# Conditioned layer: channel mix, LoRA linear, convolution, SiLU-gated MLP, residuals

A Trainium2 kernel in raw Bass, and a series of changes to it. Each change is traced through the code, then its result is given.

The kernel runs on SP, Pool, ACT, DVE and PE as five hand-written instruction streams that are ordered only by semaphores. Operands such as y, c, h and the weights wk, w12 and w3 are each split into a float32r high part, made by an ACT copy, and a low part, made by a DVE subtraction, and PE adds up three partial products in PSUM. A first phase walks 16 row tiles through the mix (`y_tile`), the linear layer with its LoRA term (`u_tile`, `z_group`, `u_lora`) and a residual. A second phase convolves 32 blocks over the eight PSUM banks, and a third runs eight gated steps (`gate_step`, `silu`, `hidden`) and the output product. Buffers are placed at hand-chosen SBUF offsets, and several semaphores start with a lead so that the first waits on a free buffer pass.

## The inputs

The reference program's inputs, by name, type and shape:

~~~text
x: float32 [32, 64, 1024]
cond_128: float32 [32, 128]
fside_S_0: float32 [64]
L0_cond_W0: float32 [128, 128]
L0_cond_b0: float32 [128]
L0_cond_W1: float32 [128, 128]
L0_cond_b1: float32 [128]
L0_cond_W2: float32 [128, 8]
L0_cond_b2: float32 [8]
L0_cond_weight: float32 [8, 64, 64, 1]
L0_cond_bias_k: float32 [8, 64]
L0_ffn_gate: float32 [8, 16]
L0_ffn_kernel: float32 [1024, 1024]
L0_ffn_bias: float32 [1024]
L0_ffn_lora_A: float32 [16, 32, 1024]
L0_ffn_lora_B: float32 [16, 1024, 32]
L0_ffn_lora_A_shared: float32 [32, 1024]
L0_ffn_lora_B_shared: float32 [1024, 32]
L1_cond_weight: float32 [64, 16, 9]
L1_cond_c_weight: float32 [64, 128]
L1_ffn_w12: float32 [2048, 1024]
L1_ffn_b12: float32 [2048]
L1_ffn_w3: float32 [1024, 1024]
L1_ffn_b3: float32 [1024]
~~~

## The kernel

This version passes the check below. Parts that the changes do not touch are left out, as marked.

~~~python
import numpy as np
import concourse.bass as bass
from concourse import mybir
from contextlib import ExitStack
F32 = mybir.dt.float32
F32R = mybir.dt.float32r
ALU = mybir.AluOpType
ACT = mybir.ActivationFunctionType
AX = mybir.AxisListType
P = 128
NB, NC, NL = 32, 64, 1024
ROWS = NB * NC
TILES = ROWS // P
KT = NL // P
HALF = 512
NE, ND = 8, 128
NG, ROWS_G = 8, ROWS // 8
TG = ROWS_G // P
NLORA, RANK = 16, 32
OC = 4
NPART = NC // OC
OCT, R8 = 4, 8
PH, BLK = 8, NL // 8
CG, GRP, TAPS = 16, 4, 9
PAD = TAPS // 2
RB = ROWS // HALF
NJ = NL // P
def layered_kernel(nc, x, cond, fside, c0_w0, c0_b0, c0_w1, c0_b1, c0_w2, c0_b2, c0_weight, c0_bias_k,
# ... lines 29 to 33 left out
    x1_dram = nc.dram_tensor("x1_scratch", [ROWS, NL], F32).ap()
    h_dram = nc.dram_tensor("h_scratch", [NJ, P, ROWS], F32).ap()
    lb_dram = nc.dram_tensor("lora_b_scratch", [NG + 1, 2, RANK, NL], F32).ap()
    bias_dram = nc.dram_tensor("bias_scratch", [2, ROWS], F32).ap()
    ctx = ExitStack()
    with ctx:
        BASE = -(-nc.sbuf_base // 64) * 64
        def at(name, shape, kb, dt=F32):
            return nc.alloc_sbuf_tensor_at(name, shape, dt, offset=BASE + int(kb * 1024))
        def sem(name):
            return ctx.enter_context(nc.semaphore(name))
        wk_hi = at("wk_hi", [P, KT, NL], 0, F32R)
        wk_lo = at("wk_lo", [P, KT, NL], 32, F32R)
        NA = (NG + 1) * RANK
# ... lines 48 to 83 left out
        def tiny(name, shape):
            k = next(small)
            for _ in range(-(-4 * int(np.prod(shape[1:])) // 32) - 1):
                next(small)
            return at(name, shape, k / 32)
# ... lines 89 to 117 left out
        ps = ctx.enter_context(nc.psum_tensor("ps", [P, 8 * HALF], F32))
        def bank(n, k=1):
            return ps[:, n * HALF:(n + k) * HALF]
# ... lines 121 to 138 left out
        lg_mm, nmax_made, exp_made = sem("lg_mm"), sem("nmax_made"), sem("exp_made")
        att_made, att_mm, att_taken = sem("att_made"), sem("att_mm"), sem("att_taken")
        part_mm, part_taken = sem("part_mm"), sem("part_taken")
        mix_mm, mix_made = sem("mix_mm"), sem("mix_made")
        bias_mm, bias_made = sem("bias_mm"), sem("bias_made")
        yb_stored, cb_stored, bias_loaded = sem("yb_stored"), sem("cb_stored"), sem("bias_loaded")
        c_bias_loaded = [sem(f"c_bias_loaded{s}") for s in range(2)]
        wpad_made, taps_mm, taps_made = sem("wpad_made"), sem("taps_mm"), sem("taps_made")
        las_mm, las_hi_made, las_lo_made = sem("las_mm"), sem("las_hi_made"), sem("las_lo_made")
        gate_made = sem("gate_made")
        lbs_turned, lbs_made = sem("lbs_turned"), sem("lbs_made")
        lb_hi_made = sem("lb_hi_made")
        ring_mm = sem("ring_mm")
# ... lines 152 to 186 left out
        N_RING = 8
        LA_BANKS, LB_BANKS = (4, 5, 6, 7), (4, 5, 7, 6)
        RAW_LBS, RAW_LB = KT, KT + 1
        RAW_LB_IN = {(RAW_LB + c) % 4: 16 * ((RAW_LB + c) // 4) + 64 for c in range(4)}
        LB_FIRST, LB_NEXT = 96, 48
        W12_USES = 2 * NJ
        def mix_result(a):
            v = ps[a * NC:(a + 1) * NC, 4 * HALF:].rearrange("p (o c t a) -> p a t c o", o=4 * OC, c=4, a=2)
            return v[:, a]
        def lb_result(n):
            return bank(LB_BANKS[n]).rearrange("p (c q b) -> p c q b", c=2, q=PH)
        def lb_part(hl, n):
            return (lb_c[hl][:, n // 2, :].rearrange("p (q c b) -> p c q b", c=4, q=PH)
                    [:, 2 * (n % 2):2 * (n % 2) + 2])
        block = ctx.enter_context(nc.Block())
        @block.sync
        def _(sp):
            def load_raw(n, src, rows=P):
                if n >= 4:
                    sp.wait_ge(raw_free, n - 3)
                sp.dma_start(raw[n % 4][0:rows, :], src).then_inc(raw_in[n % 4], 16)
            sp.dma_start(emb_s[:, :], cond).then_inc(cond_in, 16)
            sp.dma_start(w1_s[:, :], c0_w1).then_inc(mlp_in, 16)
# ... lines 210 to 216 left out
            for t in range(2):
                sp.dma_start(x_in[t][:, :], x_rows[t * P:(t + 1) * P, :]).then_inc(x_loaded[t], 16)
            def store_bias(n, src, stored):
                sp.wait_ge(bias_made, n + 1)
                sp.dma_start(bias_dram[n].rearrange("(b o) -> b o", o=NC), src[:, :]).then_inc(stored, 16)
            store_bias(0, yb_c, yb_stored)
            load_raw(0, f0_kernel[0:P, :])
            load_raw(1, f0_kernel[P:2 * P, :])
            sp.wait_ge(yb_stored, 16)
            sp.dma_start(y_bias[:, :], bias_dram[0].partition_broadcast(P)).then_inc(bias_loaded, 16)
            for k in range(2, 4):
                load_raw(k, f0_kernel[k * P:(k + 1) * P, :])
            store_bias(1, cb_c, cb_stored)
            for k in range(4, KT):
                load_raw(k, f0_kernel[k * P:(k + 1) * P, :])
            sp.wait_ge(taps_mm, 1)
            sp.dma_start(x_in[2][:, :], x_rows[2 * P:3 * P, :]).then_inc(x_loaded[2], 16)
            load_raw(RAW_LBS, lora_b_s.rearrange("(b o) r -> b (o r)", b=32), rows=32)
            lb_v = lora_b.rearrange("(a n) (c b q) r -> c a b n (q r)", n=4, c=4, b=32)
            for c in range(4):
                n = RAW_LB + c
                sp.wait_ge(raw_free, n - 3)
                for a in range(4):
                    sp.dma_start(raw[n % 4][32 * a:32 * a + 32, :].rearrange("b (n e) -> b n e", n=4),
                                 lb_v[c, a]).then_inc(raw_in[n % 4], 16)
            sp.wait_ge(lbs_made, 2)
            for hl in range(2):
                sp.dma_start(lb_dram[NG, hl], lbs_c[hl][:, :]).then_inc(lbs_stored, 16)
            sp.wait_ge(raw_free, RAW_LB + 4)
            sp.dma_start(x_in[3][:, :], x_rows[3 * P:4 * P, :]).then_inc(x_loaded[3], 16)
            lb_w = lb_dram[0:NG].rearrange("g h (k o r) n -> h o k g r n", k=2, o=2)
            for pair in range(2):
                sp.wait_ge(ring_taken, 4 + 2 * pair + 2)
                for hl in range(2):
                    for odd in range(2):
                        sp.dma_start(lb_w[hl, odd, pair], lb_c[hl][64 * odd:64 * odd + 64, pair, :]).then_inc(lb_stored, 16)
            def store_x1(t, s, made):
                sp.wait_ge(x1_made, made)
                sp.dma_start(x1_dram[ds(t * P, P), :], x1_t[s][:, :]).then_inc(x1_stored[s], 16)
            def load_lb(s, src, top):
                for n in range(2):
                    sp.dma_start(lb_1[s][top + n * RANK:top + (n + 1) * RANK, :].bitcast(F32),
                                 src[0:RANK, :]).then_inc(lb_loaded[s], 16)
                sp.dma_start(lb_2[s][top:top + 2 * RANK, :].bitcast(F32), src).then_inc(lb_loaded[s], 16)
            def group_lb(g):
                return lb_dram[ds(g, 1)].rearrange("a h r n -> (a h r) n")
            sp.wait_ge(lb_stored, 128)
            sp.wait_ge(lbs_stored, 32)
            for g in range(2):
                load_lb(g, group_lb(g), 0)
                load_lb(g, group_lb(NG), 2 * RANK)
            with sp.Fori(0, 3) as i:
                for k in range(4):
                    store_x1(i * 4 + k, k % 2, i * 4 + k + 3)
                    sp.dma_start(x_in[k][:, :], x_rows[ds((i * 4 + k + 4) * P, P), :]).then_inc(x_loaded[k], 16)
                    if k == 2:
                        sp.wait_ge(u_mm, i * 4 + 6)
                        load_lb(0, group_lb(i * 2 + 2), 0)
                sp.wait_ge(u_mm, i * 4 + 8)
                load_lb(1, group_lb(i * 2 + 3), 0)
            w12_v = w12.rearrange("(h m b j) l -> h j b m l", h=2, m=4, b=32, j=NJ)
            w3_v = w3.rearrange("(c m b) l -> c b m l", c=NJ, m=4, b=32)
            def load_w(s, src):
                for q in range(4):
                    dst = raw[s][32 * q:32 * q + 32, :].rearrange("b (m l) -> b m l", m=4)
                    sp.dma_start(dst, src(q)).then_inc(w_in[s], 16)
            def load_w12(j):
                for half in range(2):
                    if isinstance(j, int):
                        load_w(half, lambda q: w12_v[half, j, :, :, 256 * q:256 * q + 256])
                    else:
                        sp.wait_ge(w_free, j * 2 + half - 1)
                        load_w(half, lambda q: w12_v[half, ds(j, 1), :, :, 256 * q:256 * q + 256]
                               .rearrange("a b m l -> (a b) m l"))
            def load_w3(c):
                sp.wait_ge(w_free, W12_USES + c - 1)
                load_w(c % 2, lambda q: w3_v[c, :, :, 256 * q:256 * q + 256])
            x1_v = x1_dram.rearrange("(g c) e -> c g e", c=CG)
            def load_x8(cb, s):
                for p in range(PH):
                    q = (p + PAD) % PH
                    j0 = 1 if p >= PAD else 0
                    sp.dma_start(x8[s][q * CG:(q + 1) * CG, :, j0:j0 + BLK],
                                 x1_v[:, ds(cb * 4 * GRP, 4 * GRP), p * BLK:(p + 1) * BLK]).then_inc(x8_loaded[s], 16)
            store_x1(TILES - 4, 0, TILES - 1)
            store_x1(TILES - 3, 1, TILES)
            def load_c_bias(half):
                rows = slice(half * ROWS // 2, (half + 1) * ROWS // 2)
                sp.dma_start(c_bias[:, rows], bias_dram[1, rows].partition_broadcast(P)).then_inc(c_bias_loaded[half], 16)
# ... lines 306 to 323 left out
            def store_h(j, rb):
                sp.wait_ge(h_made, j * 4 + rb + 5)
                sp.dma_start(h_dram[ds(j, 1), :, rb * HALF:(rb + 1) * HALF].rearrange("a p r -> (a p) r"),
                             h_s[rb][:, :]).then_inc(h_stored[rb], 16)
# ... lines 328 to 331 left out
            def load_h(t, s):
                sp.dma_start(h_in[s][:, :, :], h_dram[:, :, ds(t * P, P)].rearrange("j p r -> p j r")).then_inc(h_loaded[s], 16)
            def load_x1(t, s):
                sp.dma_start(x1_in[s][:, :], x1_dram[ds(t * P, P), :]).then_inc(x1_loaded[s], 16)
# ... lines 336 to 356 left out
            def store_out(t, s, made, cols=slice(0, NL)):
                sp.wait_ge(out_made, made)
                sp.dma_start(out_rows[ds(t * P, P), cols], res[s][:, cols]).then_inc(out_stored[s], 16)
# ... lines 360 to 372 left out
        def _(pool):
# ... lines 374 to 386 left out
            for dst, src in ((cw_raw[:, :], c1_c_weight), (w9_raw[:, :, :], c1_weight),
                             (fside_s[:, :], fside.partition_broadcast(NB))):
                pool.dma_start(dst, src).then_inc(small_in, 16)
            def gather_la(g, s):
                for src, c0 in ((la_hi, 0), (la_lo, RANK)):
                    ins = pool.tensor_copy(la_g[s][:, :, c0:c0 + RANK], src[:, :, ds(g * RANK, RANK)].bitcast(F32))
                ins.then_inc(la_gathered, 1)
            pool.wait_ge(la_hi_made, 4)
            pool.wait_ge(ring_taken, 4)
            pool.wait_ge(las_hi_made, 1)
            pool.wait_ge(las_lo_made, 1)
            for s in range(2):
                for src, c0 in ((la_hi, 2 * RANK), (la_lo, 3 * RANK)):
                    pool.tensor_copy(la_g[s][:, :, c0:c0 + RANK], src[:, :, NG * RANK:].bitcast(F32))
                gather_la(s, s)
            fb_v = f_bias[:, :].rearrange("p (b q) -> p q b", q=PH)
            def x_plus_bias(slot, s):
                pool.tensor_tensor(x1_t[s][:, :].rearrange("p (q b) -> p q b", q=PH),
                                   x_in[slot][:, :].rearrange("p (b q) -> p q b", q=PH), fb_v, ALU.add).then_inc(xb_made, 1)
            pool.wait_ge(fbias_in, 16)
            pool.wait_ge(mix_made, 2)
            for t in range(2):
                pool.wait_ge(x_loaded[t], 16)
                x_plus_bias(t, t)
            with pool.Fori(0, 3) as i:
                for k in range(4):
                    if k in (0, 3):
                        g = i * 2 + (2 if k == 0 else 3)
                        pool.wait_ge(z_mm, i * 2 + (1 if k == 0 else 2))
                        gather_la(g, 0 if k == 0 else 1)
                    pool.wait_ge(x1_stored[k % 2], i * 32 + 16 * (k // 2 + 1))
                    pool.wait_ge(x_loaded[(k + 2) % 4], i * 16 + (16 if k < 2 else 32))
                    x_plus_bias((k + 2) % 4, k % 2)
            for t in range(TILES - 4, TILES - 2):
                pool.wait_ge(x1_stored[t % 2], 16 * (t // 2 + 1))
                pool.wait_ge(x_loaded[(t + 2) % 4], 16 * ((t + 2) // 4 + 1))
                x_plus_bias((t + 2) % 4, t % 2)
            pool.wait_ge(y_mm, 2 * TILES)
            pool.wait_ge(xb_made, TILES)
            for s in range(2):
                pool.memset(x8[s][0:P // 2, :, 0:1], 0.0)
                pool.memset(x8[s][P // 2:P, :, BLK:BLK + 1], 0.0).then_inc(pads_made, 1)
            pool.wait_ge(b3_in, 16)
            def residual(s, loaded, free):
                pool.wait_ge(x1_loaded[s], loaded)
                if free is not None:
                    pool.wait_ge(out_stored[s], free)
                pool.tensor_tensor(res[s][:, :].rearrange("p (b q) -> p q b", q=PH),
                                   x1_in[s][:, :].rearrange("p (q b) -> p q b", q=PH),
                                   b3_s[:, :].rearrange("p (b q) -> p q b", q=PH), ALU.add).then_inc(res_made, 1)
# ... lines 437 to 442 left out
        def _(act):
# ... lines 444 to 452 left out
            def la_hi_part(n):
                act.wait_ge(ring_mm, n + 1)
                act.activation(la_hi[:, 2 * n:2 * n + 2, 0:NG * RANK],
                               bank(LA_BANKS[n]).rearrange("p (a c) -> p a c", a=2), ACT.Copy).then_inc(la_hi_made, 1)
# ... lines 457 to 463 left out
            act.activation(ex[:, :], lg[:, :], ACT.Exp, bias=nmax[:, :], accum_out=esum[:, :]).then_inc(exp_made, 1)
            def wk_hi_part(k):
                act.wait_ge(raw_in[k % 4], 16 * (k // 4 + 1))
                act.activation(wk_hi[:, k, :].rearrange("p (q b) -> p q b", q=PH),
                               raw[k % 4][:, :].rearrange("p (b q) -> p q b", q=PH), ACT.Copy).then_inc(wk_hi_made, 1)
            act.wait_ge(mix_zeroed, 1)
            act.wait_ge(mix_mm, 4)
            act.activation(mix[NC:, :, NC:].rearrange("p t (c o) -> p t c o", c=4), mix_result(1), ACT.Copy).then_inc(mix_made, 1)
            act.wait_ge(las_mm, 1)
            act.wait_ge(setup_chain, 7)
            act.activation(la_hi[:, :, NG * RANK:], bank(1)[:, 256:512].rearrange("p (k r) -> p k r", r=RANK),
                           ACT.Copy).then_inc(las_hi_made, 1)
            def split_y(t, s, a):
                act.wait_ge(u_mm, t + 1)
                for h in range(2):
                    act.wait_ge(y_taken, t * 2 + h + 1)
                    act.activation(y_hi[s][:, a, 4 * h:4 * h + 4, :].rearrange("p k r -> p (k r)"),
                                   y_f[h][:, :], ACT.Copy).then_inc(y_hi_made, 1)
            wk_hi_part(0)
            split_y(0, 0, 0)
            la_hi_part(0)
            la_hi_part(1)
            split_y(1, 0, 1)
            la_hi_part(2)
            la_hi_part(3)
            for k in range(1, KT):
                wk_hi_part(k)
            with nc.allow_non_contiguous_dma(reason="a few columns of small arrays"):
                act.dma_start(f_bias[:, :], f0_bias.partition_broadcast(P)).then_inc(fbias_in, 16)
                act.dma_start(b12_s[:, :, :], b12.rearrange("(h p j) -> p h j", h=2, j=NJ)).then_inc(b12_in, 16)
            act.wait_ge(lbs_turned, 1)
            act.activation(lbs_c[0][:, :].bitcast(F32R), lbs_t[:, :], ACT.Copy).then_inc(lbs_made, 1)
            act.wait_ge(lbs_stored, 32)
            for n in range(4):
                act.wait_ge(ring_mm, 4 + n + 1)
                act.activation(lb_part(0, n).bitcast(F32R), lb_result(n), ACT.Copy).then_inc(lb_hi_made, 1)
            with act.Fori(0, 3) as i:
                for k in range(2, 6):
                    split_y(i * 4 + k, (k // 2) % 2, k % 2)
            for k in range(2, 4):
                split_y(TILES - 4 + k, 1, k % 2)
            def w12_hi_part(j, s, first=False):
                for half in range(2):
                    act.wait_ge(turned, j * 2 + half + 1)
                    if half == 0 and not first:
                        act.wait_ge(g2_mm, j * 4)
                    act.activation(w12_hi[s][:, half, :, :].rearrange("p q m -> p (q m)"), w_t[half][:, :],
                                   ACT.Copy).then_inc(w_hi_made, 1)
            w12_hi_part(0, 0, True)
            with act.Fori(0, 4) as i:
                for k in range(8):
                    act.wait_ge(c_taken, i * 8 + k + 9)
                    act.activation(c_hi[:, ds(i, 1), :, k * NC:(k + 1) * NC].rearrange("p a q (g o) -> p (a q) g o", g=GRP),
                                   c_f[k % 4][:, :].rearrange("p (g q o) -> p q g o", g=GRP, q=PH),
                                   ACT.Copy).then_inc(c_hi_made, 1)
            def silu(j, rb):
                if rb == 0:
                    act.wait_ge(silu_made, j * 4 + 1)
                    act.activation(b1_j[:, :], b12_s[:, 0, ds(j, 1)], ACT.Copy).then_inc(b1_made, 1)
                    act.wait_ge(b1_made, j + 1)
                act.wait_ge(g1_mm, j * 4 + rb + 1)
                act.wait_ge(h_made, j * 4 + rb + 3)
                act.activation(silu_s[rb % 2][:, :], bank(2 * rb), ACT.Silu, bias=b1_j[:, :]).then_inc(silu_made, 1)
            def w3_hi_part(c):
                half, col = c // 4, (c % 4) * P
                act.wait_ge(turned, W12_USES + c + 1)
                act.activation(w3_hi[half][:, :, col:col + P], w_t[c % 2][:, :].rearrange("p (j n) -> p j n", j=NJ),
                               ACT.Copy).then_inc(w_hi_made, 1)
            act.wait_ge(conv_mm, NB)
            act.wait_ge(b12_in, 16)
            with act.Fori(0, 3) as i:
                for k in range(2):
                    j = i * 2 + k
                    silu(j, 0)
                    w12_hi_part(i * 2 + k + 1, 1 - k)
# ... lines 539 to 549 left out
            w3_hi_part(3)
            def h_hi_part(t, s, loaded):
                act.wait_ge(h_loaded[s], loaded)
                act.wait_ge(o_mm, t * 2 + 2)
                act.activation(h_hi[s][:, :, :], h_in[s][:, :, :], ACT.Copy).then_inc(h_hi_made, 1)
            h_hi_part(0, 0, 16)
            silu(7, 2)
# ... lines 557 to 565 left out
        def _(dve):
            steps = [0]
            def link(ins):
                steps[0] += 1
                ins.then_inc(setup_chain, 1)
                dve.wait_ge(setup_chain, steps[0])
# ... lines 572 to 586 left out
            def la_lo_part(n):
                dve.wait_ge(la_hi_made, n + 1)
                dve.tensor_tensor(la_lo[:, 2 * n:2 * n + 2, 0:NG * RANK], bank(LA_BANKS[n]).rearrange("p (a c) -> p a c", a=2),
                                  la_hi[:, 2 * n:2 * n + 2, 0:NG * RANK], ALU.subtract).then_inc(ring_taken, 1)
            def wk_lo_part(k):
                dve.wait_ge(wk_hi_made, k + 1)
                dve.tensor_tensor(wk_lo[:, k, :].rearrange("p (q b) -> p q b", q=PH),
                                  raw[k % 4][:, :].rearrange("p (b q) -> p q b", q=PH),
                                  wk_hi[:, k, :].rearrange("p (q b) -> p q b", q=PH), ALU.subtract).then_inc(wk_lo_made, 1)
                dve.wait_ge(wk_lo_made, k + 1)
                dve.sem_inc(raw_free, 1)
# ... lines 598 to 608 left out
            dve.wait_ge(bias_mm, 1)
            dve.tensor_copy(yb_c[:, :], bank(0)[0:NB, 256:256 + NC]).then_inc(bias_made, 1)
            for q in range(4):
                dve.wait_ge(part_mm, q + 1)
# ... lines 613 to 622 left out
            dve.tensor_copy(wpad[:, 8:8 + TAPS, :], w9_raw[:, :, :].rearrange("o c k -> o k c")).then_inc(wpad_made, 1)
            dve.wait_ge(bias_mm, 2)
            dve.tensor_tensor(cb_c[:, :], bank(0)[0:NB, 320:320 + NC], fside_s[:, :], ALU.add).then_inc(bias_made, 1)
            dve.wait_ge(las_hi_made, 1)
            dve.tensor_tensor(la_lo[:, :, NG * RANK:], bank(1)[:, 256:512].rearrange("p (k r) -> p k r", r=RANK),
                              la_hi[:, :, NG * RANK:], ALU.subtract).then_inc(las_lo_made, 1)
            dve.wait_ge(taps_mm, 1)
            for half in range(2):
                last = dve.tensor_copy(taps[:, :, half, :].rearrange("p g (q o) -> p g q o", q=PH),
                                       bank(2 + half).rearrange("p (q g o) -> p g q o", q=PH, g=GRP))
            last.then_inc(taps_made, 1)
            def take_y(t, s, a, first=False):
                for h in range(2):
                    dve.wait_ge(y_mm, t * 2 + h + 1)
                    if not first:
                        dve.wait_ge(y_lo_made, t * 2 + h - 1)
                    dve.tensor_tensor(y_f[h][:, :].rearrange("p (k r) -> p k r", r=P),
                                      bank(h).rearrange("p (k r) -> p k r", r=P),
                                      y_bias[:, ds(t * P, P)].unsqueeze(1).to_broadcast([P, 4, P]), ALU.add).then_inc(y_taken, 1)
                for h in range(2):
                    dve.wait_ge(y_hi_made, t * 2 + h + 1)
                    dve.tensor_tensor(y_lo[s][:, a, 4 * h:4 * h + 4, :].rearrange("p k r -> p (k r)"),
                                      y_f[h][:, :], y_hi[s][:, a, 4 * h:4 * h + 4, :].rearrange("p k r -> p (k r)"),
                                      ALU.subtract).then_inc(y_lo_made, 1)
            def take_z(g, s, first=False):
                dve.wait_ge(z_mm, g + 1)
                if not first:
                    dve.wait_ge(u_mm, g * 2 + 2)
                z = bank(6)[:, 0:ROWS_G]
                dve.tensor_copy(z_1[s][:, :], z).then_inc(z_hi_made, 1)
                dve.wait_ge(z_hi_made, g + 1)
                for top in (0, 2 * RANK):
                    a, b = slice(top, top + RANK), slice(top + RANK, top + 2 * RANK)
                    dve.tensor_tensor(z_2[s][a, :], z[a, :], z_1[s][a, :], ALU.subtract)
                    last = dve.tensor_copy(z_2[s][b, :], z_1[s][a, :])
                last.then_inc(z_taken, 1)
            def take_x1(t, s):
                dve.wait_ge(u_mm, t + 5)
                dve.wait_ge(xb_made, t + 1)
                dve.tensor_tensor(x1_t[s][:, :], bank(2 + 2 * s, 2), x1_t[s][:, :], ALU.add).then_inc(x1_made, 1)
            wk_lo_part(0)
            dve.wait_ge(bias_loaded, 16)
            take_y(0, 0, 0, True)
            la_lo_part(0)
            la_lo_part(1)
            take_y(1, 0, 1)
            la_lo_part(2)
            la_lo_part(3)
            for k in range(1, KT):
                wk_lo_part(k)
            dve.wait_ge(raw_in[RAW_LBS % 4], 16 * (RAW_LBS // 4 + 1))
            dve.transpose(lbs_t[:, :].rearrange("p (q b o) -> p o q b", b=32, q=PH),
                          raw[RAW_LBS % 4][0:32, :].rearrange("p (o q r) -> p o q r", r=RANK, q=PH)).then_inc(lbs_turned, 1)
            dve.wait_ge(lbs_turned, 1)
            dve.sem_inc(raw_free, 1)
            for c in range(4):
                n = RAW_LB + c
                dve.wait_ge(raw_in[n % 4], RAW_LB_IN[n % 4])
                src = raw[n % 4][:, :].rearrange("p (n q k r) -> p k q n r", n=4, q=PH, k=OCT)
                for k in range(OCT):
                    last = dve.transpose(lb_t[:, k, c], src[:, k])
                last.then_inc(raw_free, 1)
                if c == 0:
                    dve.wait_ge(lbs_made, 1)
                    dve.tensor_tensor(lbs_c[1][:, :].bitcast(F32R), lbs_t[:, :], lbs_c[0][:, :], ALU.subtract).then_inc(lbs_made, 1)
            take_z(0, 0, True)
            for n in range(4):
                dve.wait_ge(lb_hi_made, n + 1)
                dve.tensor_tensor(lb_part(1, n).bitcast(F32R), lb_result(n), lb_part(0, n), ALU.subtract).then_inc(ring_taken, 1)
            take_y(2, 1, 0)
            take_x1(0, 0)
            take_y(3, 1, 1)
            take_x1(1, 1)
            take_z(1, 1, True)
            def take_group(i, k):
                t, g = i * 4 + 2 * k, i * 2 + k
                take_y(t + 2, 1 - k, 0)
                take_x1(t, 0)
                take_y(t + 3, 1 - k, 1)
                take_x1(t + 1, 1)
                take_z(g + 1, 1 - k)
            take_group(0, 1)
            with dve.Fori(1, 3) as i:
                for k in range(2):
                    take_group(i, k)
            take_y(14, 1, 0)
            take_x1(12, 0)
            take_y(15, 1, 1)
# ... lines 711 to 714 left out
            def turn(n_in, s, value, half, n_free):
                dve.wait_ge(w_in[s], value)
                if n_free is not None:
                    dve.wait_ge(w_lo_made, n_free)
                dve.transpose(w_t[half][:, :].rearrange("p (q m b) -> p q m b", q=PH, m=4),
                              raw[s][:, :].rearrange("p (m a q) -> p q m a", m=4, q=PH)).then_inc(turned, 1)
                dve.wait_ge(turned, n_in)
                dve.sem_inc(w_free, 1)
            def turn_w12(j, first=False):
                for half in range(2):
                    turn(j * 2 + half + 1, half, j * 64 + 64, half, None if first else j * 2 + half - 1)
            def w12_lo_part(j, s):
                for half in range(2):
                    dve.wait_ge(w_hi_made, j * 2 + half + 1)
                    dve.tensor_tensor(w12_lo[s][:, half, :, :].rearrange("p q m -> p (q m)"), w_t[half][:, :],
                                      w12_hi[s][:, half, :, :].rearrange("p q m -> p (q m)"), ALU.subtract).then_inc(w_lo_made, 1)
            def turn_w3(c):
                turn(W12_USES + c + 1, c % 2, 64 * (NJ + c // 2 + 1), c % 2, W12_USES + c - 1)
            def w3_lo_part(c):
                half, col = c // 4, (c % 4) * P
                dve.wait_ge(w_hi_made, W12_USES + c + 1)
                dve.tensor_tensor(w3_lo[half][:, :, col:col + P], w_t[c % 2][:, :].rearrange("p (j n) -> p j n", j=NJ),
                                  w3_hi[half][:, :, col:col + P], ALU.subtract).then_inc(w_lo_made, 1)
# ... lines 738 to 741 left out
            def c_lo_part(i, k):
                dve.wait_ge(c_hi_made, i * 8 + k + 1)
                dve.tensor_tensor(c_lo[:, ds(i, 1), :, k * NC:(k + 1) * NC].rearrange("p a q (g o) -> p (a q) g o", g=GRP),
                                  c_f[k % 4][:, :].rearrange("p (g q o) -> p q g o", g=GRP, q=PH),
                                  c_hi[:, ds(i, 1), :, k * NC:(k + 1) * NC].rearrange("p a q (g o) -> p (a q) g o", g=GRP),
                                  ALU.subtract).then_inc(c_lo_made, 1)
            def take_c(i):
                for k in range(8):
                    b = i * 8 + k
                    dve.wait_ge(conv_mm, b + 1)
                    dve.wait_ge(c_lo_made, b + 1)
                    dve.tensor_tensor(c_f[k % 4][:, :].rearrange("p (g q o) -> p g q o", g=GRP, q=PH),
                                      bank(k).rearrange("p (g q o) -> p g q o", g=GRP, q=PH),
                                      c_bias[:, ds(b * NC, NC)].rearrange("p (g o) -> p g o", g=GRP)
                                      .unsqueeze(2).to_broadcast([P, GRP, PH, CG]), ALU.add).then_inc(c_taken, 1)
                    if k:
                        c_lo_part(i, k - 1)
                c_lo_part(i, 7)
            for half in range(2):
                dve.wait_ge(c_bias_loaded[half], 16)
                with dve.Fori(2 * half, 2 * half + 2) as i:
                    take_c(i)
            def hidden(j, rb):
                dve.wait_ge(g2_mm, j * 4 + rb + 5)
                dve.wait_ge(silu_made, j * 4 + rb + 2)
                if not (isinstance(j, int) and j == 0):
                    dve.wait_ge(h_stored[rb], j * 16)
                dve.scalar_tensor_tensor(out=h_s[rb][:, :], in0=bank(2 * rb + 1), scalar=b12_s[:, 1, ds(j, 1)],
                                         in1=silu_s[rb % 2][:, :], op0=ALU.add, op1=ALU.mult).then_inc(h_made, 1)
            dve.wait_ge(b12_in, 16)
            def gate_steps(i):
                for k in range(2):
                    j = i * 2 + k
                    hidden(j, 0)
                    turn_w12(j + 1)
                    hidden(j, 1)
                    w12_lo_part(j + 1, 1 - k)
                    hidden(j, 2)
                    hidden(j, 3)
# ... lines 781 to 789 left out
            def h_lo_part(t, s):
                dve.wait_ge(h_hi_made, t + 1)
                dve.tensor_tensor(h_lo[s][:, :, :], h_in[s][:, :, :], h_hi[s][:, :, :], ALU.subtract).then_inc(h_lo_made, 1)
            def take_out(t, s):
                dve.wait_ge(res_made, t + 1)
                for half in range(2):
                    dve.wait_ge(o_mm, t * 2 + half + 5)
                    cols = slice(half * HALF, (half + 1) * HALF)
                    dve.tensor_tensor(res[s][:, cols], bank(2 * s + half), res[s][:, cols], ALU.add).then_inc(out_made, 1)
# ... lines 799 to 827 left out
        def _(pe):
# ... lines 829 to 831 left out
            def mm(o, l, r, start, stop):
                return pe.matmul(o, l, r, start=start, stop=stop)
            def products(o, l_hi, l_lo, r_hi, r_lo, first, last):
                for n, (l, r) in enumerate(((l_hi, r_hi), (l_hi, r_lo), (l_lo, r_hi))):
                    for dst, src in zip(o, r):
                        ins = mm(dst, l, src, first and n == 0, last and n == 2)
                return ins
# ... lines 839 to 869 left out
            for q in range(4):
                pe.wait_ge(part_taken, q + 1)
                for o in range(OC):
                    last = pe.transpose(bank(4 + q)[:, o * P:(o + 1) * P],
                                        mix_t[:, OC * q + o, :, :].rearrange("p d i -> p (d i)"), ident[:, :])
                last.then_inc(mix_mm, 1)
            pe.wait_ge(gate_made, 1)
            pe.wait_ge(small_in, 48)
            pe.wait_ge(las_in, 16)
            pe.transpose(bank(1)[:, 64:128], cw_raw[:, :], ident[0:NC, 0:NC])
            for k in range(KT):
                last = pe.transpose(bank(1)[:, 256 + k * RANK:256 + (k + 1) * RANK], las_raw[:, k * P:(k + 1) * P],
                                    ident[0:RANK, 0:RANK])
            last.then_inc(las_mm, 1)
            pe.wait_ge(setup_chain, 7)
            mm(bank(0)[0:NB, 320:320 + NC], emb_t[:, :], cw_t[:, :], True, True).then_inc(bias_mm, 1)
            pe.wait_ge(wpad_made, 1)
            for half in range(2):
                for q in range(PH):
                    k0 = 8 + 8 * half - q
                    last = pe.transpose(bank(2 + half)[:, q * NC:(q + 1) * NC],
                                        wpad[:, k0:k0 + PH, :].rearrange("o k c -> o (k c)"), ident[0:NC, 0:NC])
            last.then_inc(taps_mm, 1)
            def lb_results():
                for n in range(4):
                    pe.wait_ge(raw_free, RAW_LB + (2 if n == 0 else 4))
                    if n == 3:
                        pe.wait_ge(z_taken, 1)
                    dst = bank(LB_BANKS[n])
                    for odd in range(2):
                        src = lb_t[:, 2 * (n // 2) + odd, 2 * (n % 2):2 * (n % 2) + 2].rearrange("p c q b -> p (c q b)")
                        last = mm(dst[64 * odd:64 * odd + 64, :], gate_e[:, :, :].rearrange("p g r -> p (g r)"), src,
                                  True, True)
                    last.then_inc(ring_mm, 1)
            def y_tile(t, slot, loaded, first=False):
                pe.wait_ge(x_loaded[slot], loaded)
                for h in range(2):
                    if not first:
                        pe.wait_ge(y_taken, t * 2 + h - 1)
                    for k in range(4):
                        c0 = (4 * h + k) * P
                        last = mm(bank(h)[:, k * P:(k + 1) * P], x_in[slot][:, c0:c0 + P],
                                  mix[:, ds(t, 1), :].rearrange("p a r -> p (a r)"), True, True)
                    last.then_inc(y_mm, 1)
            def z_group(g, s, first=False):
                pe.wait_ge(la_gathered, g + 1)
                pe.wait_ge(y_lo_made, g * 4 + 4)
                if not first:
                    pe.wait_ge(z_taken, g)
                dst = bank(6)[:, 0:ROWS_G]
                for k in range(KT):
                    mm(dst, la_g[s][:, k, :], y_hi[s][:, :, k, :], k == 0, False)
                    last = mm(dst, la_g[s][:, k, :], y_lo[s][:, :, k, :], False, k == KT - 1)
                last.then_inc(z_mm, 1)
            def u_tile(t, s, a, lb_value, first=False):
                pe.wait_ge(y_lo_made, t * 2 + 2)
                pe.wait_ge(x1_made, t + 1)
                dst = [bank(2 + 2 * a), bank(3 + 2 * a)]
                for k in range(KT):
                    if first:
                        pe.wait_ge(wk_lo_made, k + 1)
                    products(dst, y_hi[s][:, a, k, :], y_lo[s][:, a, k, :],
                             [wk_hi[:, k, 0:HALF], wk_hi[:, k, HALF:]], [wk_lo[:, k, 0:HALF], wk_lo[:, k, HALF:]],
                             k == 0, False)
                if lb_value is not None:
                    pe.wait_ge(lb_loaded[s], lb_value)
                return dst
            def u_lora(dst, t, s, a, g):
                pe.wait_ge(z_taken, g + 1)
                rows = slice(a * P, (a + 1) * P)
                for z, b in ((z_1, lb_1), (z_2, lb_2)):
                    for half in range(2):
                        last = mm(dst[half], z[s][:, rows], b[s][:, half * HALF:(half + 1) * HALF], False, b is lb_2)
                last.then_inc(u_mm, 1)
            pe.wait_ge(mix_made, 2)
            pe.wait_ge(bias_made, 2)
# ... lines 946 to 949 left out
            for n in range(4):
                la_result(n)
            pe.wait_ge(taps_made, 1)
            dst = u_tile(0, 0, 0, None, True)
            y_tile(2, 2, 16)
            pe.wait_ge(ring_taken, 4)
            z_group(0, 0, True)
            lb_results()
            pe.wait_ge(ring_taken, N_RING - 2)
            dst1 = u_tile(1, 0, 1, None)
            pe.wait_ge(lb_loaded[0], LB_FIRST)
            u_lora(dst, 0, 0, 0, 0)
            y_tile(3, 3, 16)
            u_lora(dst1, 1, 0, 1, 0)
            pe.wait_ge(ring_taken, N_RING)
            z_group(1, 1)
            def group(i, k):
                t, g = i * 4 + 2 * k, i * 2 + k
                y_tile(t + 2, (2 * k + 2) % 4, i * 16 + (16 if k == 0 else 32))
                u_lora(u_tile(t, k, 0, i * LB_NEXT + LB_FIRST), t, k, 0, g)
                y_tile(t + 3, (2 * k + 3) % 4, i * 16 + (16 if k == 0 else 32))
                u_lora(u_tile(t + 1, k, 1, None), t + 1, k, 1, g)
                z_group(g + 1, 1 - k)
# ... lines 973 to 983 left out
            pe.wait_ge(pads_made, 2)
            def convolve(i, first=False):
                for k in range(8):
                    if first and k in (2, 4):
                        pe.wait_ge(x1_made, TILES + k // 2)
                    if k % 4 == 0:
                        pe.wait_ge(x8_loaded[k // 4], i * 128 + 128)
                    pe.wait_ge(c_taken, i * 8 + k + 1)
                    for g in range(GRP):
                        src, dst = x8[k // 4][:, (k % 4) * GRP + g, :], bank(k)[:, g * P:(g + 1) * P]
                        mm(dst, src[:, 0:BLK], taps[:, g, 0, :], True, False)
                        last = mm(dst, src[:, 1:BLK + 1], taps[:, g, 1, :], False, True)
                    last.then_inc(conv_mm, 1)
            pe.wait_ge(y_taken, 2 * TILES)
            convolve(0, True)
            with pe.Fori(1, 4) as i:
                convolve(i)
            def gate_step(j, s):
                pe.wait_ge(w_lo_made, j * 2 + 2)
                for rb in range(RB):
                    pe.wait_ge(h_made, j * 4 + rb + 1)
                    for half, done in ((0, g1_mm), (1, g2_mm)):
                        for q in range(PH):
                            last = products([bank(2 * rb + half)], w12_hi[s][:, half, q, :], w12_lo[s][:, half, q, :],
                                            [c_hi[:, rb, q, :]], [c_lo[:, rb, q, :]], q == 0, q == PH - 1)
                        last.then_inc(done, 1)
            pe.wait_ge(c_lo_made, NB + 4)
            pe.wait_ge(c_taken, NB + 8)
            with pe.Fori(0, NJ // 2) as i:
                for k in range(2):
                    gate_step(i * 2 + k, k)
            def out_tile(t, s, first=False):
                pe.wait_ge(h_lo_made, t + 1)
                pe.wait_ge(out_made, t * 2 + 2)
                for half in range(2):
                    if first:
                        pe.wait_ge(w_lo_made, W12_USES + 4 * (half + 1))
                    for j in range(NJ):
                        last = products([bank(2 * s + half)], h_hi[s][:, j, :], h_lo[s][:, j, :],
                                        [w3_hi[half][:, j, :]], [w3_lo[half][:, j, :]], j == 0, j == NJ - 1)
                    last.then_inc(o_mm, 1)
            pe.wait_ge(h_made, 4 + 4 * (NJ - 1) + 2)
            out_tile(0, 0, True)
            out_tile(1, 1)
# ... lines 1028 to 1030 left out
_INS = ['x', 'cond_128', 'fside_S_0', 'L0_cond_W0', 'L0_cond_b0', 'L0_cond_W1', 'L0_cond_b1', 'L0_cond_W2', 'L0_cond_b2',
# ... lines 1032 to 1034 left out
def kernel(**inputs):
# ... lines 1036 to 1039 left out
    for name in _INS:
        a = np.ascontiguousarray(inputs[name])
        arrays[f"in_{name}"] = a
        args.append(nc.dram_tensor(f"in_{name}", a.shape, mybir.dt.from_np(a.dtype), kind="ExternalInput").ap())
    out = nc.dram_tensor("out", (NB, NC, NL), F32, kind="ExternalOutput").ap()
# ... lines 1045 to 1048 left out
~~~

## The check

Each version is built for the chip and then run in the instruction-level simulator with its race detector on. The run must end, and the outputs must be finite and agree with the reference within bounds. A version can fail by a data race (a PSUM bank conflict among them), a semaphore race, a deadlock, NaN or inf, wrong values, a read of memory that it has not written, or a refusal by the build. The simulator fills memory that was never written with NaN and refuses most reads of bytes that still belong to an earlier tile.

## Change 1, to the kernel above

~~~diff
--- before.py
+++ after.py
@@ -481,12 +481,13 @@
                                    y_f[h][:, :], ACT.Copy).then_inc(y_hi_made, 1)
             wk_hi_part(0)
             split_y(0, 0, 0)
-            la_hi_part(0)
-            la_hi_part(1)
+            for k in range(3):
+                wk_hi_part(k + 1)
+                la_hi_part(k)
+            la_hi_part(3)
+            wk_hi_part(4)
             split_y(1, 0, 1)
-            la_hi_part(2)
-            la_hi_part(3)
-            for k in range(1, KT):
+            for k in range(5, KT):
                 wk_hi_part(k)
             with nc.allow_non_contiguous_dma(reason="a few columns of small arrays"):
                 act.dma_start(f_bias[:, :], f0_bias.partition_broadcast(P)).then_inc(fbias_in, 16)
@@ -529,6 +530,7 @@
                 act.wait_ge(turned, W12_USES + c + 1)
                 act.activation(w3_hi[half][:, :, col:col + P], w_t[c % 2][:, :].rearrange("p (j n) -> p j n", j=NJ),
                                ACT.Copy).then_inc(w_hi_made, 1)
+            act.wait_ge(c_lo_made, NB + 4)
             act.wait_ge(conv_mm, NB)
             act.wait_ge(b12_in, 16)
             with act.Fori(0, 3) as i:
@@ -663,12 +665,13 @@
             wk_lo_part(0)
             dve.wait_ge(bias_loaded, 16)
             take_y(0, 0, 0, True)
-            la_lo_part(0)
-            la_lo_part(1)
+            for k in range(3):
+                wk_lo_part(k + 1)
+                la_lo_part(k)
+            la_lo_part(3)
+            wk_lo_part(4)
             take_y(1, 0, 1)
-            la_lo_part(2)
-            la_lo_part(3)
-            for k in range(1, KT):
+            for k in range(5, KT):
                 wk_lo_part(k)
             dve.wait_ge(raw_in[RAW_LBS % 4], 16 * (RAW_LBS // 4 + 1))
             dve.transpose(lbs_t[:, :].rearrange("p (q b o) -> p o q b", b=32, q=PH),
@@ -690,8 +693,8 @@
                 dve.wait_ge(lb_hi_made, n + 1)
                 dve.tensor_tensor(lb_part(1, n).bitcast(F32R), lb_result(n), lb_part(0, n), ALU.subtract).then_inc(ring_taken, 1)
             take_y(2, 1, 0)
+            take_y(3, 1, 1)
             take_x1(0, 0)
-            take_y(3, 1, 1)
             take_x1(1, 1)
             take_z(1, 1, True)
             def take_group(i, k):
@@ -957,9 +960,9 @@
             lb_results()
             pe.wait_ge(ring_taken, N_RING - 2)
             dst1 = u_tile(1, 0, 1, None)
+            y_tile(3, 3, 16)
             pe.wait_ge(lb_loaded[0], LB_FIRST)
             u_lora(dst, 0, 0, 0, 0)
-            y_tile(3, 3, 16)
             u_lora(dst1, 1, 0, 1, 0)
             pe.wait_ge(ring_taken, N_RING)
             z_group(1, 1)
@@ -998,18 +1001,21 @@
             convolve(0, True)
             with pe.Fori(1, 4) as i:
                 convolve(i)
-            def gate_step(j, s):
+            def gate_step(j, s, first=False):
                 pe.wait_ge(w_lo_made, j * 2 + 2)
                 for rb in range(RB):
+                    if first:
+                        pe.wait_ge(c_lo_made, 8 * (rb + 1) + 4)
+                        pe.wait_ge(c_taken, NB - 8 + 2 * (rb + 1) + 8)
                     pe.wait_ge(h_made, j * 4 + rb + 1)
                     for half, done in ((0, g1_mm), (1, g2_mm)):
                         for q in range(PH):
                             last = products([bank(2 * rb + half)], w12_hi[s][:, half, q, :], w12_lo[s][:, half, q, :],
                                             [c_hi[:, rb, q, :]], [c_lo[:, rb, q, :]], q == 0, q == PH - 1)
                         last.then_inc(done, 1)
-            pe.wait_ge(c_lo_made, NB + 4)
-            pe.wait_ge(c_taken, NB + 8)
-            with pe.Fori(0, NJ // 2) as i:
+            gate_step(0, 0, True)
+            gate_step(1, 1)
+            with pe.Fori(1, NJ // 2) as i:
                 for k in range(2):
                     gate_step(i * 2 + k, k)
             def out_tile(t, s, first=False):
~~~

The change interleaves the wk and la splits, moves y_tile(3) and take_y(3) earlier, gives a peeled gate_step(0) per-rb waits, and makes ACT wait for c_lo_made before its silu loop. Two things are to be checked: whether the wait at NB + 4 orders all c_lo_part reads before silu writes silu_s, and whether each rb's waits cover the c_hi, c_lo and banks it uses.

`c_lo_part` adds 1 to `c_lo_made` in 4 trips of 8, so 32 in all, on a start of 4: the kernel's own `pe.wait_ge(c_lo_made, NB + 4)` both ends and covers every part. The new `act.wait_ge(c_lo_made, NB + 4)` passes only after the last part and stands before every `silu`. `hidden(0, 0)` waits for `silu_made` at 2, which counts the first `silu`, so `h_s` is written later still. The parts need `c_hi_made` up to 32, which ACT's 4 by 8 loop raises above the new wait, so no circle forms.

Slice `rb` of `c_hi` and `c_lo` is written in trip `i = rb`. `8 * (rb + 1) + 4` asks for all parts of trips 0 to rb, and each part has awaited its `c_hi_made`. Step rb writes banks 2rb and 2rb + 1, last read by the takes of b = 24 + 2rb and 25 + 2rb. `c_taken` starts at 8, so the later take brings it to 34 + 2rb, the value awaited. At rb = 3 the values are 36 and 40, which covers every later step.

The interleaved splits stand in the same order on ACT and DVE, so each DVE part finds its ACT part ahead of it. The moved `y_tile(3)` needs `y_taken` at 6, which `take_y(2)` raises, and `take_y(3)` needs `y_mm` at 8, which PE now raises ahead of the `u_lora` that `take_x1(0, 0)` awaits.

Verdict: it passes the check.

Result: the version passed the check.

## Change 2, on top of change 1

~~~diff
--- before.py
+++ after.py
@@ -142,6 +142,7 @@
         mix_mm, mix_made = sem("mix_mm"), sem("mix_made")
         bias_mm, bias_made = sem("bias_mm"), sem("bias_made")
         yb_stored, cb_stored, bias_loaded = sem("yb_stored"), sem("cb_stored"), sem("bias_loaded")
+        bias_rest_loaded = sem("bias_rest_loaded")
         c_bias_loaded = [sem(f"c_bias_loaded{s}") for s in range(2)]
         wpad_made, taps_mm, taps_made = sem("wpad_made"), sem("taps_mm"), sem("taps_made")
         las_mm, las_hi_made, las_lo_made = sem("las_mm"), sem("las_hi_made"), sem("las_lo_made")
@@ -196,8 +197,8 @@
         def lb_result(n):
             return bank(LB_BANKS[n]).rearrange("p (c q b) -> p c q b", c=2, q=PH)
         def lb_part(hl, n):
-            return (lb_c[hl][:, n // 2, :].rearrange("p (q c b) -> p c q b", c=4, q=PH)
-                    [:, 2 * (n % 2):2 * (n % 2) + 2])
+            return (lb_c[hl][:, n % 2, :].rearrange("p (q c b) -> p c q b", c=4, q=PH)
+                    [:, 2 * (n // 2):2 * (n // 2) + 2])
         block = ctx.enter_context(nc.Block())
         @block.sync
         def _(sp):
@@ -260,20 +261,34 @@
                 sp.dma_start(lb_2[s][top:top + 2 * RANK, :].bitcast(F32), src).then_inc(lb_loaded[s], 16)
             def group_lb(g):
                 return lb_dram[ds(g, 1)].rearrange("a h r n -> (a h r) n")
+            def load_x(t, k):
+                sp.dma_start(x_in[k][:, :], x_rows[ds(t * P, P), :]).then_inc(x_loaded[k], 16)
+            sp.wait_ge(y_mm, 4)
+            sp.wait_ge(xb_made, 2)
+            for t in (4, 5):
+                load_x(t, t - 4)
             sp.wait_ge(lb_stored, 128)
             sp.wait_ge(lbs_stored, 32)
             for g in range(2):
                 load_lb(g, group_lb(g), 0)
                 load_lb(g, group_lb(NG), 2 * RANK)
-            with sp.Fori(0, 3) as i:
+            def rows_of_x1(i, first=False):
                 for k in range(4):
+                    if first and k >= 2:
+                        sp.wait_ge(y_mm, 2 * k + 2)
+                        sp.wait_ge(xb_made, k + 1)
+                        load_x(k + 4, k)
                     store_x1(i * 4 + k, k % 2, i * 4 + k + 3)
-                    sp.dma_start(x_in[k][:, :], x_rows[ds((i * 4 + k + 4) * P, P), :]).then_inc(x_loaded[k], 16)
+                    if not first:
+                        load_x(i * 4 + k + 4, k)
                     if k == 2:
                         sp.wait_ge(u_mm, i * 4 + 6)
                         load_lb(0, group_lb(i * 2 + 2), 0)
                 sp.wait_ge(u_mm, i * 4 + 8)
                 load_lb(1, group_lb(i * 2 + 3), 0)
+            rows_of_x1(0, True)
+            with sp.Fori(1, 3) as i:
+                rows_of_x1(i)
             w12_v = w12.rearrange("(h m b j) l -> h j b m l", h=2, m=4, b=32, j=NJ)
             w3_v = w3.rearrange("(c m b) l -> c b m l", c=NJ, m=4, b=32)
             def load_w(s, src):
@@ -403,6 +418,8 @@
             def x_plus_bias(slot, s):
                 pool.tensor_tensor(x1_t[s][:, :].rearrange("p (q b) -> p q b", q=PH),
                                    x_in[slot][:, :].rearrange("p (b q) -> p q b", q=PH), fb_v, ALU.add).then_inc(xb_made, 1)
+            pool.wait_ge(lbs_made, 1)
+            pool.tensor_tensor(lbs_c[1][:, :].bitcast(F32R), lbs_t[:, :], lbs_c[0][:, :], ALU.subtract).then_inc(lbs_made, 1)
             pool.wait_ge(fbias_in, 16)
             pool.wait_ge(mix_made, 2)
             for t in range(2):
@@ -480,6 +497,11 @@
                     act.activation(y_hi[s][:, a, 4 * h:4 * h + 4, :].rearrange("p k r -> p (k r)"),
                                    y_f[h][:, :], ACT.Copy).then_inc(y_hi_made, 1)
             wk_hi_part(0)
+            act.wait_ge(taps_mm, 1)
+            for half in range(2):
+                last = act.activation(taps[:, :, half, :].rearrange("p g (q o) -> p g q o", q=PH),
+                                      bank(2 + half).rearrange("p (q g o) -> p g q o", q=PH, g=GRP), ACT.Copy)
+            last.then_inc(taps_made, 1)
             split_y(0, 0, 0)
             for k in range(3):
                 wk_hi_part(k + 1)
@@ -628,11 +650,6 @@
             dve.wait_ge(las_hi_made, 1)
             dve.tensor_tensor(la_lo[:, :, NG * RANK:], bank(1)[:, 256:512].rearrange("p (k r) -> p k r", r=RANK),
                               la_hi[:, :, NG * RANK:], ALU.subtract).then_inc(las_lo_made, 1)
-            dve.wait_ge(taps_mm, 1)
-            for half in range(2):
-                last = dve.tensor_copy(taps[:, :, half, :].rearrange("p g (q o) -> p g q o", q=PH),
-                                       bank(2 + half).rearrange("p (q g o) -> p g q o", q=PH, g=GRP))
-            last.then_inc(taps_made, 1)
             def take_y(t, s, a, first=False):
                 for h in range(2):
                     dve.wait_ge(y_mm, t * 2 + h + 1)
@@ -685,9 +702,6 @@
                 for k in range(OCT):
                     last = dve.transpose(lb_t[:, k, c], src[:, k])
                 last.then_inc(raw_free, 1)
-                if c == 0:
-                    dve.wait_ge(lbs_made, 1)
-                    dve.tensor_tensor(lbs_c[1][:, :].bitcast(F32R), lbs_t[:, :], lbs_c[0][:, :], ALU.subtract).then_inc(lbs_made, 1)
             take_z(0, 0, True)
             for n in range(4):
                 dve.wait_ge(lb_hi_made, n + 1)
@@ -704,6 +718,7 @@
                 take_y(t + 3, 1 - k, 1)
                 take_x1(t + 1, 1)
                 take_z(g + 1, 1 - k)
+            dve.wait_ge(bias_rest_loaded, 16)
             take_group(0, 1)
             with dve.Fori(1, 3) as i:
                 for k in range(2):
@@ -772,6 +787,7 @@
                 dve.scalar_tensor_tensor(out=h_s[rb][:, :], in0=bank(2 * rb + 1), scalar=b12_s[:, 1, ds(j, 1)],
                                          in1=silu_s[rb % 2][:, :], op0=ALU.add, op1=ALU.mult).then_inc(h_made, 1)
             dve.wait_ge(b12_in, 16)
+            dve.wait_ge(c_lo_made, NB + 4)
             def gate_steps(i):
                 for k in range(2):
                     j = i * 2 + k
@@ -895,12 +911,12 @@
             last.then_inc(taps_mm, 1)
             def lb_results():
                 for n in range(4):
-                    pe.wait_ge(raw_free, RAW_LB + (2 if n == 0 else 4))
+                    pe.wait_ge(raw_free, RAW_LB + 2 * (n // 2) + 2)
                     if n == 3:
                         pe.wait_ge(z_taken, 1)
                     dst = bank(LB_BANKS[n])
                     for odd in range(2):
-                        src = lb_t[:, 2 * (n // 2) + odd, 2 * (n % 2):2 * (n % 2) + 2].rearrange("p c q b -> p (c q b)")
+                        src = lb_t[:, 2 * (n % 2) + odd, 2 * (n // 2):2 * (n // 2) + 2].rearrange("p c q b -> p (c q b)")
                         last = mm(dst[64 * odd:64 * odd + 64, :], gate_e[:, :, :].rearrange("p g r -> p (g r)"), src,
                                   True, True)
                     last.then_inc(ring_mm, 1)
~~~

The change regroups lb_part and lb_results by n % 2, loads x_in earlier, moves the taps and lbs_c[1] work to ACT and Pool, and adds DVE waits on bias_rest_loaded and c_lo_made. Two things are to be checked: whether bias_rest_loaded is raised to 16 for DVE's wait, and whether SP's ring_taken values cover both lb_part writes of each lb_c pair before its stores.

The diff creates `bias_rest_loaded` and uses it in one other line, `dve.wait_ge(bias_rest_loaded, 16)`. A name made here cannot stand in an unchanged line, so the count stays 0 and DVE would stop before `take_group(0, 1)`. DVE gets that far only past `take_x1(0, 0)`, which needs the first `u_lora`. That call follows PE's wait on `lb_loaded[0]`, which SP raises after `lb_stored` reaches 128. The stores examined next therefore come first.

With `n % 2` choosing the pair, n = 0 and n = 2 now fill `lb_c[hl][:, 0, :]`, and n = 2 supplies c = 2 and 3. Four `la_lo_part` calls bring `ring_taken` to 4, and the subtractions for n = 0 to 3 bring it to 5, 6, 7 and 8. SP keeps `4 + 2 * pair + 2`, which is 6 for pair 0: n = 0 and n = 1 only, and n = 1 lies in pair 1.

The first store reads all 1024 columns of `lb_c[0]` pair 0. ACT's write of `lb_part(0, 2)` is counted only from 7 on, so nothing orders it before that read, and the two race.

Verdict: it fails with a data race.

Result: the version failed with a data race.

~~~text
RaceCondition: Single-core race (core 0)
READ(lb_c_hi_94) without proper synchronization with prior op WRITE(lb_c_hi_94) which is Activation instruction #34, but this READ is only synchronized with Activation instructions through #33. The current op is SDMA packets on HWDGE queue of SP (qSPDynamicHW) engines 0,1,2,3,4,5,6,7 (#43 on engine 0).
Prior Instruction I-960 : ACT Activation wait:S[ring_mm]>=7 out=[dt.float32r@lb_c_hi_94_set+64:[[2048, 128], [32, 2], [128, 8], [1, 32]]] in=[dt.float32@ps_set+3584:[[4096, 128], [1, 512]], 0, 1, 0] func=ActivationFunctionType.Copy  update:S[lb_hi_made]++1
[cut]
~~~

## Change 3, on top of change 1

~~~diff
--- before.py
+++ after.py
@@ -142,6 +142,7 @@
         mix_mm, mix_made = sem("mix_mm"), sem("mix_made")
         bias_mm, bias_made = sem("bias_mm"), sem("bias_made")
         yb_stored, cb_stored, bias_loaded = sem("yb_stored"), sem("cb_stored"), sem("bias_loaded")
+        bias_rest_loaded = sem("bias_rest_loaded")
         c_bias_loaded = [sem(f"c_bias_loaded{s}") for s in range(2)]
         wpad_made, taps_mm, taps_made = sem("wpad_made"), sem("taps_mm"), sem("taps_made")
         las_mm, las_hi_made, las_lo_made = sem("las_mm"), sem("las_hi_made"), sem("las_lo_made")
@@ -196,8 +197,8 @@
         def lb_result(n):
             return bank(LB_BANKS[n]).rearrange("p (c q b) -> p c q b", c=2, q=PH)
         def lb_part(hl, n):
-            return (lb_c[hl][:, n // 2, :].rearrange("p (q c b) -> p c q b", c=4, q=PH)
-                    [:, 2 * (n % 2):2 * (n % 2) + 2])
+            return (lb_c[hl][:, n % 2, :].rearrange("p (q c b) -> p c q b", c=4, q=PH)
+                    [:, 2 * (n // 2):2 * (n // 2) + 2])
         block = ctx.enter_context(nc.Block())
         @block.sync
         def _(sp):
@@ -223,9 +224,12 @@
             load_raw(0, f0_kernel[0:P, :])
             load_raw(1, f0_kernel[P:2 * P, :])
             sp.wait_ge(yb_stored, 16)
-            sp.dma_start(y_bias[:, :], bias_dram[0].partition_broadcast(P)).then_inc(bias_loaded, 16)
+            def load_y_bias(r0, r1, loaded):
+                sp.dma_start(y_bias[:, r0:r1], bias_dram[0, r0:r1].partition_broadcast(P)).then_inc(loaded, 16)
+            load_y_bias(0, HALF, bias_loaded)
             for k in range(2, 4):
                 load_raw(k, f0_kernel[k * P:(k + 1) * P, :])
+            load_y_bias(HALF, ROWS, bias_rest_loaded)
             store_bias(1, cb_c, cb_stored)
             for k in range(4, KT):
                 load_raw(k, f0_kernel[k * P:(k + 1) * P, :])
@@ -246,7 +250,7 @@
             sp.dma_start(x_in[3][:, :], x_rows[3 * P:4 * P, :]).then_inc(x_loaded[3], 16)
             lb_w = lb_dram[0:NG].rearrange("g h (k o r) n -> h o k g r n", k=2, o=2)
             for pair in range(2):
-                sp.wait_ge(ring_taken, 4 + 2 * pair + 2)
+                sp.wait_ge(ring_taken, 4 + pair + 3)
                 for hl in range(2):
                     for odd in range(2):
                         sp.dma_start(lb_w[hl, odd, pair], lb_c[hl][64 * odd:64 * odd + 64, pair, :]).then_inc(lb_stored, 16)
@@ -403,6 +407,8 @@
             def x_plus_bias(slot, s):
                 pool.tensor_tensor(x1_t[s][:, :].rearrange("p (q b) -> p q b", q=PH),
                                    x_in[slot][:, :].rearrange("p (b q) -> p q b", q=PH), fb_v, ALU.add).then_inc(xb_made, 1)
+            pool.wait_ge(lbs_made, 1)
+            pool.tensor_tensor(lbs_c[1][:, :].bitcast(F32R), lbs_t[:, :], lbs_c[0][:, :], ALU.subtract).then_inc(lbs_made, 1)
             pool.wait_ge(fbias_in, 16)
             pool.wait_ge(mix_made, 2)
             for t in range(2):
@@ -480,6 +486,11 @@
                     act.activation(y_hi[s][:, a, 4 * h:4 * h + 4, :].rearrange("p k r -> p (k r)"),
                                    y_f[h][:, :], ACT.Copy).then_inc(y_hi_made, 1)
             wk_hi_part(0)
+            act.wait_ge(taps_mm, 1)
+            for half in range(2):
+                last = act.activation(taps[:, :, half, :].rearrange("p g (q o) -> p g q o", q=PH),
+                                      bank(2 + half).rearrange("p (q g o) -> p g q o", q=PH, g=GRP), ACT.Copy)
+            last.then_inc(taps_made, 1)
             split_y(0, 0, 0)
             for k in range(3):
                 wk_hi_part(k + 1)
@@ -628,11 +639,6 @@
             dve.wait_ge(las_hi_made, 1)
             dve.tensor_tensor(la_lo[:, :, NG * RANK:], bank(1)[:, 256:512].rearrange("p (k r) -> p k r", r=RANK),
                               la_hi[:, :, NG * RANK:], ALU.subtract).then_inc(las_lo_made, 1)
-            dve.wait_ge(taps_mm, 1)
-            for half in range(2):
-                last = dve.tensor_copy(taps[:, :, half, :].rearrange("p g (q o) -> p g q o", q=PH),
-                                       bank(2 + half).rearrange("p (q g o) -> p g q o", q=PH, g=GRP))
-            last.then_inc(taps_made, 1)
             def take_y(t, s, a, first=False):
                 for h in range(2):
                     dve.wait_ge(y_mm, t * 2 + h + 1)
@@ -685,9 +691,6 @@
                 for k in range(OCT):
                     last = dve.transpose(lb_t[:, k, c], src[:, k])
                 last.then_inc(raw_free, 1)
-                if c == 0:
-                    dve.wait_ge(lbs_made, 1)
-                    dve.tensor_tensor(lbs_c[1][:, :].bitcast(F32R), lbs_t[:, :], lbs_c[0][:, :], ALU.subtract).then_inc(lbs_made, 1)
             take_z(0, 0, True)
             for n in range(4):
                 dve.wait_ge(lb_hi_made, n + 1)
@@ -704,6 +707,7 @@
                 take_y(t + 3, 1 - k, 1)
                 take_x1(t + 1, 1)
                 take_z(g + 1, 1 - k)
+            dve.wait_ge(bias_rest_loaded, 16)
             take_group(0, 1)
             with dve.Fori(1, 3) as i:
                 for k in range(2):
@@ -772,6 +776,7 @@
                 dve.scalar_tensor_tensor(out=h_s[rb][:, :], in0=bank(2 * rb + 1), scalar=b12_s[:, 1, ds(j, 1)],
                                          in1=silu_s[rb % 2][:, :], op0=ALU.add, op1=ALU.mult).then_inc(h_made, 1)
             dve.wait_ge(b12_in, 16)
+            dve.wait_ge(c_lo_made, NB + 4)
             def gate_steps(i):
                 for k in range(2):
                     j = i * 2 + k
@@ -895,12 +900,12 @@
             last.then_inc(taps_mm, 1)
             def lb_results():
                 for n in range(4):
-                    pe.wait_ge(raw_free, RAW_LB + (2 if n == 0 else 4))
+                    pe.wait_ge(raw_free, RAW_LB + 2 * (n // 2) + 2)
                     if n == 3:
                         pe.wait_ge(z_taken, 1)
                     dst = bank(LB_BANKS[n])
                     for odd in range(2):
-                        src = lb_t[:, 2 * (n // 2) + odd, 2 * (n % 2):2 * (n % 2) + 2].rearrange("p c q b -> p (c q b)")
+                        src = lb_t[:, 2 * (n % 2) + odd, 2 * (n // 2):2 * (n // 2) + 2].rearrange("p c q b -> p (c q b)")
                         last = mm(dst[64 * odd:64 * odd + 64, :], gate_e[:, :, :].rearrange("p g r -> p (g r)"), src,
                                   True, True)
                     last.then_inc(ring_mm, 1)
~~~

The change splits the y_bias load in two, regroups lb_part and lb_results by n % 2 with new ring_taken values, and moves the taps and lbs_c[1] work to ACT and Pool. Two things are to be checked: whether each take_y reads only y_bias columns whose load has been awaited, and whether ring_taken at 4 + pair + 3 covers both lb_part writes of that lb_c pair.

`load_y_bias(0, HALF, bias_loaded)` fills columns 0 to 511 of `y_bias`, and the second call fills 512 to 2047, each adding 16 to a semaphore of its own. Both are issued after `sp.wait_ge(yb_stored, 16)`. `take_y(t)` reads 128 columns from t * 128, so t = 0 to 3 stay in the first load, behind `dve.wait_ge(bias_loaded, 16)`. The first larger t is 4, in `take_group(0, 1)`, and the new `dve.wait_ge(bias_rest_loaded, 16)` stands directly before that call.

`la_lo_part` brings `ring_taken` to 4, and the subtraction for n brings it to 5 + n. Pair 0 now holds n = 0 and 2, pair 1 holds n = 1 and 3. SP waits for 7, which counts n = 0 to 2, then for 8, which counts all. Each subtraction first awaits `lb_hi_made` at n + 1, so ACT's half is covered too.

PE's `raw_free` values of 11 and 13 match c = 0, 1 and c = 2, 3 in `lb_t`. The moved work has one writer each: ACT alone raises `taps_made`, and Pool alone takes `lbs_made` from 1 to 2.

Verdict: it passes the check.

Result: the version passed the check.
